# Layer-0 chunk pipeline of a three-layer CIN kernel rescheduled across group boundaries on all engines

A Trainium2 kernel in raw Bass, reviewed for correctness before it was run.

## The reference

~~~python
import numpy as np
import jax
import jax.numpy as jnp
def _softmax(x, axis=-1):
    return jax.nn.softmax(x, axis=axis)
def _gelu(x):
    return jax.nn.gelu(x, approximate=True)
def _silu(x):
    return jax.nn.silu(x)
def _sigmoid(x):
    return jax.nn.sigmoid(x)
def _layernorm(x, axis=-1, eps=1e-05):
    m = jnp.mean(x, axis=axis, keepdims=True)
    v = jnp.var(x, axis=axis, keepdims=True)
    return (x - m) / jnp.sqrt(v + eps)
def _scatter_add(tgt, idx, src, axis=0):
    return tgt.at[idx].add(src)
def _segment_sum(src, seg, n):
    return jax.ops.segment_sum(src, seg, n)
kernel_name = 'mk_rec_standalone_d1_rec_r8_11a73a'
def setup_inputs(seed: int=0):
    np.random.seed(seed)
    _w = jnp.asarray
    def _rec_inputs():
        import jax
        import jax.numpy as jnp
        _rk = jax.random.key(seed)
        r_x = -0.000611745 + 1.00059 * jax.random.normal(jax.random.fold_in(_rk, 1), (512, 39, 16), jnp.float32)
        return r_x
    r_x = _rec_inputs()
    def _L0_rec_setup():
        import jax, jax.numpy as jnp
        import numpy as np
        F0 = 39
        CIN_SIZES = [128, 128, 128]
        B, D = (512, 16)
        def _cin_forward(x, weights, biases):
            x0 = x
            xk = x
            fields = [F0] + CIN_SIZES
            outs = []
            for idx, s in enumerate(CIN_SIZES):
                fk = fields[idx]
                w = weights[idx].reshape(F0, fk, s)
                out = jnp.einsum('bid,bjd,ijs->bsd', x0, xk, w) + biases[idx][None, :, None]
                outs.append(out)
                xk = out
            res = jnp.concatenate(outs[1:], axis=1)
            return jnp.sum(res, axis=-1)
        key = jax.random.key(seed)
        ks = jax.random.split(key, 7)
        fields = [F0] + CIN_SIZES
        inp = {'x': jax.random.normal(ks[0], (B, F0, D), dtype=jnp.float32)}
        for i, s in enumerate(CIN_SIZES):
            m = fields[i] * F0
            inp[f'w{i}'] = jax.random.normal(ks[1 + 2 * i], (m, s), dtype=jnp.float32) * (2.0 / (m + s)) ** 0.5
            inp[f'b{i}'] = jax.random.normal(ks[2 + 2 * i], (s,), dtype=jnp.float32) * 0.02
        return inp
    _L0_rec_all = _L0_rec_setup()
    _L0_rec_in = {k: v for k, v in _L0_rec_all.items() if k in ('w0', 'b0', 'w1', 'b1', 'w2', 'b2')}
    del _L0_rec_all
    return {'r_x': r_x, 'L0_rec_w0': _L0_rec_in['w0'], 'L0_rec_b0': _L0_rec_in['b0'], 'L0_rec_w1': _L0_rec_in['w1'], 'L0_rec_b1': _L0_rec_in['b1'], 'L0_rec_w2': _L0_rec_in['w2'], 'L0_rec_b2': _L0_rec_in['b2']}
def reference(r_x, L0_rec_w0, L0_rec_b0, L0_rec_w1, L0_rec_b1, L0_rec_w2, L0_rec_b2):
    import jax
    import jax.numpy as jnp
    def _L0_rec_ref(x, w0, b0, w1, b1, w2, b2):
        import jax, jax.numpy as jnp
        import numpy as np
        F0 = 39
        CIN_SIZES = [128, 128, 128]
        B, D = (512, 16)
        def _cin_forward(x, weights, biases):
            x0 = x
            xk = x
            fields = [F0] + CIN_SIZES
            outs = []
            for idx, s in enumerate(CIN_SIZES):
                fk = fields[idx]
                w = weights[idx].reshape(F0, fk, s)
                out = jnp.einsum('bid,bjd,ijs->bsd', x0, xk, w) + biases[idx][None, :, None]
                outs.append(out)
                xk = out
            res = jnp.concatenate(outs[1:], axis=1)
            return jnp.sum(res, axis=-1)
        return _cin_forward(x, [w0, w1, w2], [b0, b1, b2])
    y = _L0_rec_ref(r_x, L0_rec_w0, L0_rec_b0, L0_rec_w1, L0_rec_b1, L0_rec_w2, L0_rec_b2)
    return y
_drawn_inputs = setup_inputs
def setup_inputs(seed=0):
    import zlib
    import numpy as np
    out = dict(_drawn_inputs(seed))
    spreads = {}
    factors = {'L0_rec_b0': 3.951}
    for name, (base, spread) in spreads.items():
        noise = np.random.default_rng([zlib.crc32(name.encode()), seed]).standard_normal(out[name].shape)
        drawn = base * np.exp(spread * noise) if base else spread * noise
        out[name] = jnp.asarray(drawn.astype(out[name].dtype))
    for name, factor in factors.items():
        out[name] = (out[name] * factor).astype(out[name].dtype)
    return out
~~~

## The kernel before

This version passed the check below.

~~~python
import concourse.bass as bass
from concourse import mybir
from contextlib import ExitStack
B, F, D, S = 512, 39, 16, 128
P = 128
N = B * D
NT = N // P
TG = 4
NG = NT // TG
GN = TG * P
BT = P // D
BG = TG * BT
PG = 2
SHIFTS = F // 2 + 1
SC = P // F
NCH = -(-SHIFTS // SC)
ROWS = [F * min(SC, SHIFTS - SC * c) for c in range(NCH)]
R = F * SC
XB = [(0, 4), (4, NCH)]
QI = 4
NQ = -(-F // QI)
WIDE = [min(QI, F - QI * k) for k in range(NQ)]
GQ = TG * NQ
VQ = [1, 3, 6, 8]
SQ = [0, 2, 4, 5, 7, 9]
NV, NS = len(VQ), len(SQ)
VOPS = QI * NV
ACC, SUM, RAW = 0, QI, 2 * QI
BIAS = RAW + WIDE[SQ[-1]]
SLOTS = BIAS + 1
ADDS = NS - 3
FOLD = 3
GC = F + 1
RING = 3
VBODY, SBODY = NV * TG * PG, NS * TG * PG
PAIRS_AT = {4 * c + 1: c for c in range(NCH)}
ROUND_AT = {4 * c + 4: c for c in range(NCH)}
SPLIT_AT = {4 * c + 6: c for c in range(NCH)}
LAYER0_AT = {4 * c + 9: c for c in range(NCH)}
H0_ROUND_AT, H0_SPLIT_AT = 35, 36
FOLD_AT = [3, 6, 8]
INTO_G_AT = 1
COPY_G_AT = 4
HB = B // 2
HG = NG // 2
W2S = NCH * GN // 512
LATE_AT = 12
def last_use(index, ring, body):
    bank = index % ring
    same = [j for j in range(index) if j % ring == bank]
    return same[-1] if same else max(j for j in range(body) if j % ring == bank) - body
def build(nc, xt2, xn, w0p, w0q, w1, w2, b0, b1, b2, mask, ident, out):
    f32 = mybir.dt.float32
    f32r = mybir.dt.float32r
    ALU = mybir.AluOpType
    ACT = mybir.ActivationFunctionType
    AX = mybir.AxisListType
    ctx = ExitStack()
    with ctx:
        def sb(name, shape, dt=f32):
            return ctx.enter_context(nc.sbuf_tensor(name, shape, dt))
        def pb(name):
            return ctx.enter_context(nc.psum_tensor(name, [P, 512], f32))
        def sem(name):
            return ctx.enter_context(nc.semaphore(name))
        w0h = sb("w0h", [R, NCH, S], f32r)
        w0l = sb("w0l", [R, NCH, S], f32r)
        wh = sb("wh", [P, F * S], f32r)
        wl = sb("wl", [P, F * S], f32r)
        xa = [sb(f"xa{p}", [R, GN]) for p in range(2)]
        xb = sb("xb", [P, NCH, GN])
        xg = [sb(f"xg{p}", [P, TG, F]) for p in range(2)]
        xs = [sb(f"xs{p}", [P, TG, 2, F]) for p in range(2)]
        zf = [sb(f"zf{p}", [R, GN]) for p in range(2)]
        zh = [sb(f"zh{p}", [R, GN], f32r) for p in range(2)]
        zl = [sb(f"zl{p}", [R, GN], f32r) for p in range(2)]
        h0h = [sb(f"h0h{p}", [P, GN], f32r) for p in range(2)]
        h0l = [sb(f"h0l{p}", [P, GN], f32r) for p in range(2)]
        prod = sb("prod", [P, NS - 1, QI * S])
        slots = [sb(f"slots{p}", [P, SLOTS, S]) for p in range(2)]
        h1 = sb("h1", [P, S])
        h1h = sb("h1h", [P, S], f32r)
        h1l = sb("h1l", [P, S], f32r)
        xblk = [sb(f"xblk{p}", [P, 2, GC, BT], f32r) for p in range(2)]
        gg = [sb(f"gg{p}", [P, GC, BG]) for p in range(2)]
        G = sb("G", [P, NG, GC, BG])
        b0c = sb("b0c", [P, 1])
        b2c = sb("b2c", [P, 1])
        b2d = sb("b2d", [P, 1])
        msk = sb("msk", [P, BT])
        idn = sb("idn", [P, P])
        one = sb("one", [P, 1])
        def staged(rows, g, n):
            return G[0:rows, g:g - (-n // (GC * BG)), :, :].rearrange("p g c b -> p (g c b)")[:, 0:n]
        w0a, w0b, w0f = (staged(R, g, NCH * S).rearrange("p (c s) -> p c s", c=NCH) for g in range(3))
        w1f = staged(P, NG + (-F * S // (GC * BG)), F * S)
        w2f = xb[:, :, :].rearrange("p c n -> p (c n)")
        y1s, y2s = (s[:, :, :].rearrange("p c s -> p (c s)")[:, 0:B] for s in slots)
        osb = prod
        bankv = [pb(f"bankv{n}") for n in range(RING)]
        banks = [pb(f"banks{n}") for n in range(RING)]
        bankh = pb("bankh")
        bankg = pb("bankg")
        s_const = sem("const_loaded")
        s_w0in = sem("w0_loaded")
        s_w1in = [sem(f"w1_loaded{k}") for k in range(0, NQ, 2)]
        s_w2in = [sem(f"w2_loaded{n}") for n in range(2)]
        s_x = [sem(f"x_loaded{p}") for p in range(2)]
        s_xp = [sem(f"x_pairs_loaded{n}") for n in range(len(XB))]
        s_w0 = sem("w0_split")
        s_wh = sem("w_rounded")
        s_wl = sem("w_split")
        s_b2 = sem("b2_scaled")
        s_z = sem("pairs_made")
        s_zh = sem("pairs_rounded")
        s_zl = sem("pairs_split")
        s_l0 = sem("pairs_used")
        s_h0h = sem("h0_rounded")
        s_h0l = sem("h0_split")
        s_t = sem("quad_ready")
        s_v = sem("products_added")
        s_s = sem("quad_multiplied")
        s_q = sem("products_summed")
        s_f = sem("tile_folded")
        s_xs = sem("x_split")
        s_xk = sem("blocks_ready")
        s_mk = sem("constants_ready")
        s_g = sem("g_ready")
        s_ge = sem("g_copied")
        s_gs = [sem(f"g_stored{p}") for p in range(2)]
        s_gh = sem("g_rounded")
        s_gl = sem("g_split")
        s_gu = sem("g_used")
        s_yc = sem("y_halves_copied")
        s_yt = sem("y_turned")
        s_yo = sem("y_copied")
        s_out = sem("y_stored")
        block = ctx.enter_context(nc.Block())
        def bodies(eng, body):
            body(0, True, False)
            with eng.Fori(1, NG // PG - 1) as r:
                body(r, False, False)
            body(NG // PG - 1, False, True)
        def turns(r):
            for p in range(PG):
                for q in range(TG):
                    g = r * PG + p
                    yield g, p, q, g * TG + q, p * TG + q
        def columns(k):
            return slice(QI * S * k, QI * S * k + S * WIDE[k])
        def w1_pair(k):
            return slice(QI * S * k, columns(min(k + 1, NQ - 1)).stop)
        @block.sync
        def _(sp):
            def load_pairs(col, p, n):
                x0 = xt2[0:F, bass.ds(col, GN)]
                lo, hi = XB[n]
                for s in range(SC):
                    if n == 0:
                        sp.dma_start(xa[p][s * F:(s + 1) * F, :], x0).then_inc(s_xp[n], 16)
                    m = min(hi, -(-(SHIFTS - s) // SC)) - lo
                    sp.dma_start(xb[s * F:(s + 1) * F, lo:lo + m, :],
                                 bass.AP(x0.tensor, x0.offset + (s + SC * lo) * N, [[N, F], [SC * N, m], [1, GN]])
                                 ).then_inc(s_xp[n], 16)
            def load_columns(tile, p):
                sp.dma_start(xg[p][:, :, :], xn[:, bass.ds(tile, TG), :]).then_inc(s_x[p], 16)
            load_pairs(0, 0, 0)
            load_pairs(0, 0, 1)
            load_columns(0, 0)
            for n, (lo, hi) in enumerate(XB):
                sp.wait_ge(s_z, hi)
                load_pairs(GN, 1, n)
            load_columns(TG, 1)
            def body(r, first, last):
                for p in range(PG):
                    g = r * PG + p
                    col, tile, before = (v if isinstance(v, int) else sp.snap(v)
                                         for v in ((g + 2) * GN, (g + 1) * TG, g - 1))
                    if not (first and p == 0):
                        if first:
                            sp.wait_ge(s_wl, NQ)
                        sp.wait_ge(s_ge, g * TG)
                        sp.dma_start(G[:, bass.ds(before, 1), :, :], gg[1 - p][:, :, :]).then_inc(s_gs[1 - p], 16)
                        if not (last and p == PG - 1):
                            load_columns(tile, 1 - p)
                    if not last:
                        for n, (lo, hi) in enumerate(XB):
                            sp.wait_ge(s_z, (g + 1) * NCH + hi)
                            load_pairs(col, p, n)
                    elif p == 0:
                        sp.wait_ge(s_z, NG * NCH)
                        sp.dma_start(w2f[:, 0:W2S * 512], w2[:, 0:W2S * 512]).then_inc(s_w2in[0], 16)
            bodies(sp, body)
            sp.wait_ge(s_wl, NQ + NQ - W2S)
            sp.dma_start(w2f[:, 0:F * S - W2S * 512], w2[:, W2S * 512:F * S]).then_inc(s_w2in[1], 16)
            sp.wait_ge(s_ge, NT)
            sp.dma_start(G[:, NG - 1:NG, :, :], gg[(NG - 1) % 2][:, :, :]).then_inc(s_gs[(NG - 1) % 2], 16)
            for bt in range(B // P):
                sp.wait_ge(s_yo, bt + 1)
                sp.dma_start(out[bt * P:(bt + 1) * P, :], osb[:, bt, 0:2 * S]).then_inc(s_out, 16)
            sp.wait_ge(s_out, 16 * (B // P))
        @block.scalar
        def _(act):
            act.dma_start(w0a, w0p).then_inc(s_w0in, 16)
            act.dma_start(w0b, w0q).then_inc(s_w0in, 16)
            act.dma_start(b0c[:, :], b0).then_inc(s_const, 16)
            act.dma_start(b2c[:, :], b2).then_inc(s_const, 16)
            for p in range(2):
                act.dma_start(slots[p][:, BIAS, :], b1.partition_broadcast(P)).then_inc(s_const, 16)
            act.dma_start(msk[:, :], mask).then_inc(s_const, 16)
            act.dma_start(idn[:, :], ident).then_inc(s_const, 16)
            for k in range(0, NQ, 2):
                act.dma_start(w1f[:, w1_pair(k)], w1[:, w1_pair(k)]).then_inc(s_w1in[k // 2], 16)
            def round_pairs(g, c, p):
                e = (p + c) % 2
                act.wait_ge(s_z, g * NCH + (c + 1))
                if not (isinstance(g, int) and g == 0 and c < 2):
                    act.wait_ge(s_l0, g * NCH + (c - 1))
                nc.scalar.activation(zh[e][0:ROWS[c], :], zf[e][0:ROWS[c], :], ACT.Copy).then_inc(s_zh, 1)
            def round_h0(g, p):
                act.wait_ge(s_l0, (g + 1) * NCH)
                nc.scalar.activation(h0h[p][:, :], bankh[:, :], ACT.Identity,
                                     bias=b0c[:, 0:1]).then_inc(s_h0h, 1)
            def copy_g(t, ti):
                q, p = ti % TG, ti // TG % 2
                act.wait_ge(s_g, t + 1)
                nc.scalar.activation(gg[p][:, :, q * BT:(q + 1) * BT],
                                     bankg[:, 0:GC * BT].rearrange("p (c b) -> p c b", b=BT),
                                     ACT.Copy).then_inc(s_ge, 1)
            act.wait_ge(s_const, 16 * 6)
            nc.scalar.mul(b2d[:, :], b2c[:, :], float(D)).then_inc(s_b2, 1)
            act.wait_ge(s_w0, 1)
            nc.scalar.activation(w0h[:, :, :], w0f, ACT.Copy).then_inc(s_w0, 1)
            for c in range(NCH):
                round_pairs(0, c, 0)
            for k in range(NQ):
                if k == 4:
                    round_h0(0, 0)
                act.wait_ge(s_w1in[k // 2], 16)
                nc.scalar.activation(wh[:, columns(k)], w1f[:, columns(k)], ACT.Copy).then_inc(s_wh, 1)
            def body(r, first, last):
                for g, p, q, t, ti in turns(r):
                    if q == 0:
                        act.wait_ge(s_x[p], (r + 1) * 16)
                    for k in range(NQ):
                        u = q * NQ + k
                        if k in SQ:
                            n = SQ.index(k)
                            act.wait_ge(s_t, g * GQ + (u + 1))
                            if n == 0 and not (first and ti == 0):
                                act.wait_ge(s_v, t * VOPS + (QI - VOPS))
                            elif n < NS - 1 and not (first and ti == 0):
                                act.wait_ge(s_q, t * ADDS + (max(n - 1, 1) - ADDS))
                            elif n == NS - 1 and not (first and ti < 2):
                                act.wait_ge(s_f, t * FOLD + (1 - 2 * FOLD))
                            bank = banks[(ti * NS + n) % RING]
                            for m in range(WIDE[k]):
                                i = QI * k + m
                                to = prod[:, n, m * S:(m + 1) * S] if n < NS - 1 else slots[ti % 2][:, RAW + m, :]
                                a = nc.scalar.activation(to, bank[:, m * S:(m + 1) * S], ACT.Copy,
                                                         scale=xg[p][:, q, i:i + 1])
                            a.then_inc(s_s, 1)
                        if not (last and p == PG - 1):
                            if u in ROUND_AT:
                                round_pairs(g + 1, ROUND_AT[u], 1 - p)
                            if u == H0_ROUND_AT:
                                round_h0(g + 1, 1 - p)
                        if k == COPY_G_AT and not (first and ti < 2):
                            if q == 2 and not first:
                                act.wait_ge(s_gs[p], r * 16)
                            copy_g(t - 2, (ti - 2) % (TG * PG))
            bodies(act, body)
            def round_w2(k):
                if k == 0:
                    act.wait_ge(s_t, NG * GQ)
                    act.wait_ge(s_w2in[0], 16)
                if k == W2S:
                    act.wait_ge(s_w2in[1], 16)
                c = columns(k)
                c0 = c.start if k < W2S else c.start - W2S * 512
                nc.scalar.activation(wh[:, c], w2f[:, c0:c0 + c.stop - c.start], ACT.Copy).then_inc(s_wh, 1)
            round_w2(0)
            copy_g(NT - 2, TG * PG - 2)
            for h in range(2):
                if h == 1:
                    act.wait_ge(s_gs[0], 16 * (NG // 2))
                    act.wait_ge(s_gs[1], 16 * (NG // 2))
                elif h == 0:
                    act.wait_ge(s_gs[0], 16 * (HG // 2))
                    act.wait_ge(s_gs[1], 16 * (HG // 2))
                for i in range(F):
                    if h == 0 and i % QI == QI - 2 and i // QI + 1 < NQ:
                        round_w2(i // QI + 1)
                    m = h * F + i
                    if m >= 4:
                        act.wait_ge(s_gu, m - 3)
                    nc.scalar.activation(
                        h0h[m // 2 % 2][:, m % 2 * HB:(m % 2 + 1) * HB].rearrange("p (g b) -> p g b", b=BG),
                        G[:, h * HG:(h + 1) * HG, i, :], ACT.Copy).then_inc(s_gh, 1)
                    if h == 0 and i == LATE_AT + 2:
                        copy_g(NT - 1, TG * PG - 1)
                    if h == 1 and i == 4:
                        act.wait_ge(s_b2, 1)
                        nc.scalar.activation(y1s.rearrange("p (g b) -> p g b", b=BG), G[:, :, F, :],
                                             ACT.Copy).then_inc(s_yc, 1)
                        nc.scalar.activation(y2s[:, 0:HB], bankv[0][:, 0:HB], ACT.Identity,
                                             bias=b2d[:, 0:1]).then_inc(s_yc, 1)
            act.wait_ge(s_gu, 2 * F)
            nc.scalar.activation(y2s[:, HB:B], bankv[1][:, 0:HB], ACT.Identity,
                                 bias=b2d[:, 0:1]).then_inc(s_yc, 1)
        @block.vector
        def _(dve):
            def pairs(g, c, p):
                e = (p + c) % 2
                if not (isinstance(g, int) and g == 0 and c < 2):
                    dve.wait_ge(s_zl, g * NCH + (c - 1))
                nc.vector.tensor_tensor(zf[e][0:ROWS[c], :], xa[p][0:ROWS[c], :], xb[0:ROWS[c], c, :],
                                        ALU.mult).then_inc(s_z, 1)
            def split_h0(g, p):
                dve.wait_ge(s_h0h, g + 1)
                nc.vector.scalar_tensor_tensor(out=h0l[p][:, :], in0=bankh[:, :], scalar=b0c[:, 0:1],
                                               in1=h0h[p][:, :].bitcast(f32), op0=ALU.add,
                                               op1=ALU.subtract).then_inc(s_h0l, 1)
            def fold(t, a, step):
                if step == 0:
                    dve.wait_ge(s_s, (t + 1) * NS)
                    dve.wait_ge(s_q, (t + 1) * ADDS)
                    dve.wait_ge(s_v, (t + 1) * VOPS)
                    if isinstance(t, int) and t == NT - 1:
                        dve.wait_ge(s_f, t * FOLD)
                    nc.vector.tensor_reduce(h1[:, :], slots[a][:, :, :].rearrange("p c s -> p s c"),
                                            AX.X, ALU.add).then_inc(s_f, 1)
                elif step == 1:
                    dve.wait_ge(s_f, t * FOLD + 1)
                    if not (isinstance(t, int) and t == 0):
                        dve.wait_ge(s_g, t)
                    nc.vector.tensor_copy(h1h[:, :], h1[:, :]).then_inc(s_f, 1)
                else:
                    dve.wait_ge(s_f, t * FOLD + 2)
                    nc.vector.tensor_tensor(h1l[:, :], h1[:, :], h1h[:, :].bitcast(f32),
                                            ALU.subtract).then_inc(s_f, 1)
            dve.wait_ge(s_w0in, 32)
            nc.vector.tensor_tensor(w0f, w0a, w0b, ALU.add).then_inc(s_w0, 1)
            for c in range(NCH):
                for n, (lo, hi) in enumerate(XB):
                    if c == lo:
                        dve.wait_ge(s_xp[n], 16 * SC * (2 - n))
                pairs(0, c, 0)
                if c == 0:
                    dve.wait_ge(s_w0, 2)
                    nc.vector.tensor_tensor(w0l[:, :, :], w0f, w0h[:, :, :].bitcast(f32),
                                            ALU.subtract).then_inc(s_w0, 1)
            dve.wait_ge(s_const, 16 * 6)
            for k in range(NQ):
                if k == 4:
                    split_h0(0, 0)
                dve.wait_ge(s_wh, k + 1)
                nc.vector.tensor_tensor(wl[:, columns(k)], w1f[:, columns(k)], wh[:, columns(k)].bitcast(f32),
                                        ALU.subtract).then_inc(s_wl, 1)
            def body(r, first, last):
                for g, p, q, t, ti in turns(r):
                    a = ti % 2
                    if q == 0:
                        dve.wait_ge(s_x[p], (r + 1) * 16)
                    for k in range(NQ):
                        u = q * NQ + k
                        if k in VQ:
                            n = VQ.index(k)
                            dve.wait_ge(s_t, g * GQ + (u + 1))
                            if n == 0:
                                dve.wait_ge(s_s, t * NS + 1)
                            for m in range(QI):
                                i = QI * k + m
                                if n:
                                    dve.wait_ge(s_v, t * VOPS + (QI * (n - 1) + m + 1))
                                part = slots[a][:, ACC + m, :]
                                nc.vector.scalar_tensor_tensor(
                                    out=part, in0=bankv[(ti * NV + n) % RING][:, m * S:(m + 1) * S],
                                    scalar=xg[p][:, q, i:i + 1],
                                    in1=part if n else prod[:, 0, m * S:(m + 1) * S],
                                    op0=ALU.mult, op1=ALU.add).then_inc(s_v, 1)
                        if not (last and p == PG - 1):
                            if u in PAIRS_AT:
                                c = PAIRS_AT[u]
                                for n, (lo, hi) in enumerate(XB):
                                    if c == lo:
                                        dve.wait_ge(s_xp[n], (g + 2) * 16 * SC * (2 - n))
                                pairs(g + 1, c, 1 - p)
                            if u == H0_SPLIT_AT:
                                split_h0(g + 1, 1 - p)
                        if k in FOLD_AT and not (first and ti == 0):
                            fold(t - 1, 1 - a, FOLD_AT.index(k))
            bodies(dve, body)
            for step in range(FOLD):
                fold(NT - 1, (NT - 1) % 2, step)
            for h in range(2):
                for i in range(F):
                    m = h * F + i
                    dve.wait_ge(s_gh, m + 1)
                    hi = h0h[m // 2 % 2][:, m % 2 * HB:(m % 2 + 1) * HB].rearrange("p (g b) -> p g b", b=BG)
                    lo = h0l[m // 2 % 2][:, m % 2 * HB:(m % 2 + 1) * HB].rearrange("p (g b) -> p g b", b=BG)
                    nc.vector.tensor_tensor(lo, G[:, h * HG:(h + 1) * HG, i, :], hi.bitcast(f32),
                                            ALU.subtract).then_inc(s_gl, 1)
            for bt in range(B // P):
                dve.wait_ge(s_yt, bt + 1)
                nc.vector.tensor_copy(osb[:, bt, 0:2 * S], banks[bt % 2][:, 0:2 * S]).then_inc(s_yo, 1)
        @block.gpsimd
        def _(pool):
            for p in range(2):
                nc.gpsimd.memset(xblk[p][:, :, :, :].bitcast(f32), 0.0).then_inc(s_mk, 1)
            nc.gpsimd.memset(one[:, :], 1.0).then_inc(s_mk, 1)
            pool.wait_ge(s_mk, 3)
            pool.wait_ge(s_const, 16 * 6)
            for p in range(2):
                nc.gpsimd.tensor_copy(xblk[p][:, 0, F, :], msk[:, :]).then_inc(s_mk, 1)
            def split_pairs(g, c, p):
                e = (p + c) % 2
                pool.wait_ge(s_zh, g * NCH + (c + 1))
                nc.gpsimd.tensor_tensor(zl[e][0:ROWS[c], :], zf[e][0:ROWS[c], :],
                                        zh[e][0:ROWS[c], :].bitcast(f32), ALU.subtract).then_inc(s_zl, 1)
            for c in range(NCH):
                split_pairs(0, c, 0)
            def body(r, first, last):
                for g, p, q, t, ti in turns(r):
                    a = ti % 2
                    sums = slots[a][:, SUM:SUM + QI, :].rearrange("p c s -> p (c s)")
                    if q == 0:
                        pool.wait_ge(s_x[p], (r + 1) * 16)
                        nc.gpsimd.tensor_tensor(xs[p][:, :, 0, :].bitcast(f32r), xg[p][:, :, :],
                                                one[:, :].unsqueeze(2).broadcast_to([P, TG, F]),
                                                ALU.mult).then_inc(s_xs, 1)
                        pool.wait_ge(s_xs, 2 * g + 1)
                        nc.gpsimd.tensor_tensor(xs[p][:, :, 1, :], xg[p][:, :, :], xs[p][:, :, 0, :],
                                                ALU.subtract).then_inc(s_xs, 1)
                        pool.wait_ge(s_xs, 2 * g + 2)
                    for k in range(NQ):
                        u = q * NQ + k
                        if k in SQ and 2 <= SQ.index(k) < NS - 1:
                            n = SQ.index(k)
                            pool.wait_ge(s_s, t * NS + (n + 1))
                            if n == 2:
                                if not (first and ti < 2):
                                    pool.wait_ge(s_f, t * FOLD + (1 - 2 * FOLD))
                                nc.gpsimd.tensor_tensor(sums, prod[:, 1, :], prod[:, 2, :],
                                                        ALU.add).then_inc(s_q, 1)
                            else:
                                pool.wait_ge(s_q, t * ADDS + (n - 2))
                                nc.gpsimd.tensor_tensor(sums, sums, prod[:, n, :], ALU.add).then_inc(s_q, 1)
                        if u in SPLIT_AT and not (last and p == PG - 1):
                            split_pairs(g + 1, SPLIT_AT[u], 1 - p)
                        if k == 3:
                            if first and ti < 2:
                                pool.wait_ge(s_mk, 5)
                            else:
                                pool.wait_ge(s_g, t - 1)
                            nc.gpsimd.tensor_tensor(
                                xblk[a][:, :, 0:F, :], xs[p][:, q, :, :].unsqueeze(3).broadcast_to([P, 2, F, BT]),
                                msk[:, :].unsqueeze(1).unsqueeze(1).broadcast_to([P, 2, F, BT]),
                                ALU.mult).then_inc(s_xk, 1)
            bodies(pool, body)
            for k in range(NQ):
                pool.wait_ge(s_wh, NQ + k + 1)
                c = columns(k)
                c0 = c.start if k < W2S else c.start - W2S * 512
                nc.gpsimd.tensor_tensor(wl[:, c], w2f[:, c0:c0 + c.stop - c.start], wh[:, c].bitcast(f32),
                                        ALU.subtract).then_inc(s_wl, 1)
        @block.tensor
        def _(pe):
            def product(o, ah, al, bh, bl, start=True, stop=True):
                nc.tensor.matmul(o, ah, bh, start=start, stop=False)
                nc.tensor.matmul(o, ah, bl, start=False, stop=False)
                return nc.tensor.matmul(o, al, bh, start=False, stop=stop)
            def layer0(g, c, p):
                n, e = ROWS[c], (p + c) % 2
                pe.wait_ge(s_zl, g * NCH + (c + 1))
                product(bankh[:, :], w0h[0:n, c, :], w0l[0:n, c, :], zh[e][0:n, :], zl[e][0:n, :],
                        start=(c == 0), stop=(c == NCH - 1)).then_inc(s_l0, 1)
            def into_g(t, a):
                pe.wait_ge(s_f, (t + 1) * FOLD)
                pe.wait_ge(s_xk, t + 1)
                if not (isinstance(t, int) and t == 0):
                    pe.wait_ge(s_ge, t)
                product(bankg[:, 0:GC * BT], h1h[:, :], h1l[:, :],
                        xblk[a][:, 0, :, :].rearrange("p c b -> p (c b)"),
                        xblk[a][:, 1, :, :].rearrange("p c b -> p (c b)")).then_inc(s_g, 1)
            pe.wait_ge(s_w0, 3)
            for c in range(NCH):
                layer0(0, c, 0)
            def body(r, first, last):
                for g, p, q, t, ti in turns(r):
                    for k in range(NQ):
                        u = q * NQ + k
                        if u == 0:
                            pe.wait_ge(s_h0l, g + 1)
                        if first and ti == 0:
                            pe.wait_ge(s_wl, k + 1)
                        if k in VQ:
                            index = ti * NV + VQ.index(k)
                            before = last_use(index, RING, VBODY)
                            if not (first and before < 0):
                                pe.wait_ge(s_v, t * VOPS + QI * (before + 1 - ti * NV))
                            bank = bankv[index % RING]
                        else:
                            index = ti * NS + SQ.index(k)
                            before = last_use(index, RING, SBODY)
                            if not (first and before < 0):
                                pe.wait_ge(s_s, t * NS + (before + 1 - ti * NS))
                            bank = banks[index % RING]
                        columns_q = slice(q * P, (q + 1) * P)
                        product(bank[:, 0:S * WIDE[k]], h0h[p][:, columns_q], h0l[p][:, columns_q],
                                wh[:, columns(k)], wl[:, columns(k)]).then_inc(s_t, 1)
                        if u in LAYER0_AT and not (last and p == PG - 1):
                            if LAYER0_AT[u] == 0:
                                pe.wait_ge(s_h0l, g + 1)
                            layer0(g + 1, LAYER0_AT[u], 1 - p)
                        if k == INTO_G_AT and not (first and ti < 2):
                            into_g(t - 2, ti % 2)
            bodies(pe, body)
            into_g(NT - 2, NT % 2)
            for h in range(2):
                for i in range(F):
                    m = h * F + i
                    if h == 0 and i % QI == 0:
                        pe.wait_ge(s_wl, NQ + i // QI + 1)
                    pe.wait_ge(s_gl, m + 1)
                    bs = slice(m % 2 * HB, (m % 2 + 1) * HB)
                    product(bankv[h][:, 0:HB], wh[:, i * S:(i + 1) * S], wl[:, i * S:(i + 1) * S],
                            h0h[m // 2 % 2][:, bs], h0l[m // 2 % 2][:, bs],
                            start=(i == 0), stop=(i == F - 1)).then_inc(s_gu, 1)
                    if h == 0 and i == LATE_AT:
                        into_g(NT - 1, (NT - 1) % 2)
            for bt in range(B // P):
                if bt == 0:
                    pe.wait_ge(s_yc, 2)
                if bt * P == HB:
                    pe.wait_ge(s_yc, 3)
                if bt >= 2:
                    pe.wait_ge(s_yo, bt - 1)
                nc.tensor.transpose(banks[bt % 2][:, 0:S], y1s[:, bt * P:(bt + 1) * P], idn[:, :])
                nc.tensor.transpose(banks[bt % 2][:, S:2 * S], y2s[:, bt * P:(bt + 1) * P],
                                    idn[:, :]).then_inc(s_yt, 1)
def kernel(r_x, L0_rec_w0, L0_rec_b0, L0_rec_w1, L0_rec_b1, L0_rec_w2, L0_rec_b2):
    import numpy as np
    import concourse.bacc as bacc
    from concourse.bass_utils import run_bass_kernel_spmd
    x = np.asarray(r_x)
    xt = x.transpose(1, 0, 2).reshape(F, N)
    w0 = np.asarray(L0_rec_w0).reshape(F, F, S)
    w0p = np.zeros((R, NCH, S), w0.dtype)
    w0q = np.zeros((R, NCH, S), w0.dtype)
    i = np.arange(F)
    for k in range(SHIFTS):
        c, r = divmod(k, SC)
        w0p[r * F:(r + 1) * F, c] = w0[i, (i + k) % F]
        if k:
            w0q[r * F:(r + 1) * F, c] = w0[(i + k) % F, i]
    arrays = {
        "xt2": np.concatenate([xt, xt[:SC * NCH]], axis=0),
        "xn": x.reshape(NT, BT, F, D).transpose(1, 3, 0, 2).reshape(P, NT, F),
        "w0p": w0p,
        "w0q": w0q,
        "w1": np.asarray(L0_rec_w1).reshape(F, S, S).transpose(1, 0, 2).reshape(S, F * S),
        "w2": np.asarray(L0_rec_w2).reshape(F, S, S).transpose(1, 0, 2).reshape(S, F * S),
        "b0": np.asarray(L0_rec_b0).reshape(S, 1),
        "b1": np.asarray(L0_rec_b1).reshape(S),
        "b2": np.asarray(L0_rec_b2).reshape(S, 1),
        "mask": np.kron(np.eye(BT, dtype=np.float32), np.ones((D, 1), np.float32)),
        "ident": np.eye(P, dtype=np.float32),
    }
    nc = bacc.Bacc("TRN2", target_bir_lowering=False, num_devices=1)
    ins, args = {}, []
    for name, a in arrays.items():
        ins[f"in_{name}"] = np.ascontiguousarray(a)
        args.append(nc.dram_tensor(f"in_{name}", a.shape, mybir.dt.from_np(a.dtype), kind="ExternalInput").ap())
    args.append(nc.dram_tensor("out_y", (B, 2 * S), mybir.dt.float32, kind="ExternalOutput").ap())
    build(nc, *args)
    r = run_bass_kernel_spmd(nc, [ins], core_ids=[0])
    return r.results[0]["out_y"]
~~~

## The change

Each group of four tiles also prepares the next group's layer-0 input in seven chunks: DVE forms pair products, ACT rounds them, Pool takes the remainder and PE accumulates. The change describes this schedule by one start offset per step (`PAIRS_U`, `ROUND_U`, `SPLIT_U`, `LAYER0_U`) and a common spacing. An offset may be negative, in which case that chunk is issued near the end of the group before, and for group 1 in the preamble. The chain therefore starts earlier, so rounding can begin at step 0 of a group and the layer-0 output is ready sooner.

~~~diff
--- before.py
+++ after.py
@@ -32,13 +32,14 @@
 FOLD = 3
 GC = F + 1
 RING = 3
 VBODY, SBODY = NV * TG * PG, NS * TG * PG
-PAIRS_AT = {4 * c + 1: c for c in range(NCH)}
-ROUND_AT = {4 * c + 4: c for c in range(NCH)}
-SPLIT_AT = {4 * c + 6: c for c in range(NCH)}
-LAYER0_AT = {4 * c + 9: c for c in range(NCH)}
-H0_ROUND_AT, H0_SPLIT_AT = 35, 36
+PAIRS_U, ROUND_U, SPLIT_U, LAYER0_U, SPACE = -3, 0, 3, 8, 4
+def chunk_steps(u0):
+    return {(u0 + SPACE * c) % GQ: (c, 1 if u0 + SPACE * c >= 0 else 2) for c in range(NCH)}
+def early(u0):
+    return [c for c in range(NCH) if u0 + SPACE * c < 0]
+H0_ROUND_AT, H0_SPLIT_AT = 34, 36
 FOLD_AT = [3, 6, 8]
 INTO_G_AT = 1
 COPY_G_AT = 4
 HB = B // 2
@@ -232,8 +233,10 @@
             act.wait_ge(s_w0, 1)
             nc.scalar.activation(w0h[:, :, :], w0f, ACT.Copy).then_inc(s_w0, 1)
             for c in range(NCH):
                 round_pairs(0, c, 0)
+            for c in early(ROUND_U):
+                round_pairs(1, c, 1)
             for k in range(NQ):
                 if k == 4:
                     round_h0(0, 0)
                 act.wait_ge(s_w1in[k // 2], 16)
@@ -259,13 +262,13 @@
                                 to = prod[:, n, m * S:(m + 1) * S] if n < NS - 1 else slots[ti % 2][:, RAW + m, :]
                                 a = nc.scalar.activation(to, bank[:, m * S:(m + 1) * S], ACT.Copy,
                                                          scale=xg[p][:, q, i:i + 1])
                             a.then_inc(s_s, 1)
-                        if not (last and p == PG - 1):
-                            if u in ROUND_AT:
-                                round_pairs(g + 1, ROUND_AT[u], 1 - p)
-                            if u == H0_ROUND_AT:
-                                round_h0(g + 1, 1 - p)
+                        c, ahead = chunk_steps(ROUND_U).get(u, (0, 0))
+                        if ahead and not (last and p + ahead >= PG):
+                            round_pairs(g + ahead, c, (p + ahead) % 2)
+                        if u == H0_ROUND_AT and not (last and p == PG - 1):
+                            round_h0(g + 1, 1 - p)
                         if k == COPY_G_AT and not (first and ti < 2):
                             if q == 2 and not first:
                                 act.wait_ge(s_gs[p], r * 16)
                             copy_g(t - 2, (ti - 2) % (TG * PG))
@@ -311,8 +314,11 @@
         @block.vector
         def _(dve):
             def pairs(g, c, p):
                 e = (p + c) % 2
+                for n, (lo, hi) in enumerate(XB):
+                    if c == lo:
+                        dve.wait_ge(s_xp[n], (g + 1) * 16 * SC * (2 - n))
                 if not (isinstance(g, int) and g == 0 and c < 2):
                     dve.wait_ge(s_zl, g * NCH + (c - 1))
                 nc.vector.tensor_tensor(zf[e][0:ROWS[c], :], xa[p][0:ROWS[c], :], xb[0:ROWS[c], c, :],
                                         ALU.mult).then_inc(s_z, 1)
@@ -341,18 +347,18 @@
                                             ALU.subtract).then_inc(s_f, 1)
             dve.wait_ge(s_w0in, 32)
             nc.vector.tensor_tensor(w0f, w0a, w0b, ALU.add).then_inc(s_w0, 1)
             for c in range(NCH):
-                for n, (lo, hi) in enumerate(XB):
-                    if c == lo:
-                        dve.wait_ge(s_xp[n], 16 * SC * (2 - n))
                 pairs(0, c, 0)
                 if c == 0:
                     dve.wait_ge(s_w0, 2)
                     nc.vector.tensor_tensor(w0l[:, :, :], w0f, w0h[:, :, :].bitcast(f32),
                                             ALU.subtract).then_inc(s_w0, 1)
             dve.wait_ge(s_const, 16 * 6)
             for k in range(NQ):
+                if k == 5:
+                    for c in early(PAIRS_U):
+                        pairs(1, c, 1)
                 if k == 4:
                     split_h0(0, 0)
                 dve.wait_ge(s_wh, k + 1)
                 nc.vector.tensor_tensor(wl[:, columns(k)], w1f[:, columns(k)], wh[:, columns(k)].bitcast(f32),
@@ -378,17 +384,13 @@
                                     out=part, in0=bankv[(ti * NV + n) % RING][:, m * S:(m + 1) * S],
                                     scalar=xg[p][:, q, i:i + 1],
                                     in1=part if n else prod[:, 0, m * S:(m + 1) * S],
                                     op0=ALU.mult, op1=ALU.add).then_inc(s_v, 1)
-                        if not (last and p == PG - 1):
-                            if u in PAIRS_AT:
-                                c = PAIRS_AT[u]
-                                for n, (lo, hi) in enumerate(XB):
-                                    if c == lo:
-                                        dve.wait_ge(s_xp[n], (g + 2) * 16 * SC * (2 - n))
-                                pairs(g + 1, c, 1 - p)
-                            if u == H0_SPLIT_AT:
-                                split_h0(g + 1, 1 - p)
+                        c, ahead = chunk_steps(PAIRS_U).get(u, (0, 0))
+                        if ahead and not (last and p + ahead >= PG):
+                            pairs(g + ahead, c, (p + ahead) % 2)
+                        if u == H0_SPLIT_AT and not (last and p == PG - 1):
+                            split_h0(g + 1, 1 - p)
                         if k in FOLD_AT and not (first and ti == 0):
                             fold(t - 1, 1 - a, FOLD_AT.index(k))
             bodies(dve, body)
             for step in range(FOLD):
@@ -419,8 +421,10 @@
                 nc.gpsimd.tensor_tensor(zl[e][0:ROWS[c], :], zf[e][0:ROWS[c], :],
                                         zh[e][0:ROWS[c], :].bitcast(f32), ALU.subtract).then_inc(s_zl, 1)
             for c in range(NCH):
                 split_pairs(0, c, 0)
+            for c in early(SPLIT_U):
+                split_pairs(1, c, 1)
             def body(r, first, last):
                 for g, p, q, t, ti in turns(r):
                     a = ti % 2
                     sums = slots[a][:, SUM:SUM + QI, :].rearrange("p c s -> p (c s)")
@@ -445,10 +449,11 @@
                                                         ALU.add).then_inc(s_q, 1)
                             else:
                                 pool.wait_ge(s_q, t * ADDS + (n - 2))
                                 nc.gpsimd.tensor_tensor(sums, sums, prod[:, n, :], ALU.add).then_inc(s_q, 1)
-                        if u in SPLIT_AT and not (last and p == PG - 1):
-                            split_pairs(g + 1, SPLIT_AT[u], 1 - p)
+                        c, ahead = chunk_steps(SPLIT_U).get(u, (0, 0))
+                        if ahead and not (last and p + ahead >= PG):
+                            split_pairs(g + ahead, c, (p + ahead) % 2)
                         if k == 3:
                             if first and ti < 2:
                                 pool.wait_ge(s_mk, 5)
                             else:
@@ -508,12 +513,13 @@
                             bank = banks[index % RING]
                         columns_q = slice(q * P, (q + 1) * P)
                         product(bank[:, 0:S * WIDE[k]], h0h[p][:, columns_q], h0l[p][:, columns_q],
                                 wh[:, columns(k)], wl[:, columns(k)]).then_inc(s_t, 1)
-                        if u in LAYER0_AT and not (last and p == PG - 1):
-                            if LAYER0_AT[u] == 0:
+                        c, ahead = chunk_steps(LAYER0_U).get(u, (0, 0))
+                        if ahead and not (last and p + ahead >= PG):
+                            if c == 0:
                                 pe.wait_ge(s_h0l, g + 1)
-                            layer0(g + 1, LAYER0_AT[u], 1 - p)
+                            layer0(g + ahead, c, (p + ahead) % 2)
                         if k == INTO_G_AT and not (first and ti < 2):
                             into_g(t - 2, ti % 2)
             bodies(pe, body)
             into_g(NT - 2, NT % 2)
~~~

## The check

The check is the build for the chip, then a run in the instruction-level simulator with its race detector on. The run must end, and the outputs must be finite and agree with the reference within bounds. The ways it can end:

A. it passes
B. a data race: two accesses to the same memory (SBUF, PSUM or DRAM) that nothing orders, a PSUM bank conflict among them
C. a semaphore race: a wait that different increments can meet, or an increment or clear that is not ordered with a wait and can change what the wait sees
D. deadlock or hang: instructions wait on each other for ever, whether the build finds the cycle, the simulator stops, or the run times out
E. NaN or inf turns up in an output or on the way
F. wrong values: finite, but they differ from the reference by more than the check allows
G. a read of memory that was never written or still holds another tile's data, or an access out of bounds
H. the build refuses the kernel: no space, an operand or instruction that the hardware rules do not allow, or a check of the builder such as low-precision accumulation
I. the chip stops the program with an error

## The review, before the run

**Schedule in numbers.** GQ = 40 and NCH = 7.
- Pairs: c=0 at u=37 with `ahead` 2, then c=1..6 at u=1,5,…,21.
- Rounds are at 0..24, splits at 3..27, layer 0 at 8..32. Only `early(PAIRS_U)` is non-empty: [0].
- Group 1 chunk 0 comes from the preamble (`if k == 5`). Group g+2 chunk 0 comes from u=37 of group g.
- The guard `last and p + ahead >= PG` drops groups 16 and 17 only. `s_z` therefore rises strictly in chunk order and ends at 112, which SP awaits before loading `w2f` over `xb`.

**`zf`, parity and reuse.** With j = 7g+c, e=(p+c)%2 equals j%2 because 7 is odd. `pairs` waits `s_zl >= j-1`, so split j-2 is done, and that split had waited for round j-2. For the preamble call this is `s_zl >= 6`, and chunk 5 is the previous owner of `zf[1]`. Safe.

**`zh`/`zl`.** A round waits `s_l0 >= j-1`. The split waits for the round, so its write to `zl` is also ordered after PE's read of j-2. Safe.

**`xa`/`xb` with the earlier read.** SP loads group g+2 after `s_z >= (g+1)*NCH + hi`. Groups up to g are then finished, which frees `xa[p]`, and chunks lo..hi of g+1 have been read from `xb`.
- The early read waits `s_xp[0] >= (g+3)*96` in the new group numbering. Six DMAs of 16 per group make 96, so only complete loads can meet it.
- The next n=0 load waits for chunk 3 of g+2, so it cannot add to the semaphore while this wait is pending. `s_xp[1]` follows the same pattern with 48.

**SP progress before u=37.** In iteration g, SP waits `s_ge >= 4g` (ACT u=14), chunk 3 (DVE u=9) and chunk 6 (DVE u=21). None depends on DVE u=37. In the preamble SP waits only for `s_z` 4 and 7, both before the early call. The `s_wl >= NQ` wait comes later, at p=1. No cycle.

**Least trusted place: round(c) on ACT at u=4c.** It waits for layer 0 of chunk c-2, which PE issues at the same u=4c. Before, PE had a three-step lead.
- That layer 0 needs Pool's split at u=4c-5, whose adds need ACT products no later than 4c-5 and round c-2 at ACT u=4c-8.
- At PE u=8 the V bank needs the DVE quad at u=1. At u=12 the S bank needs ACT u=7. At u=16 the V bank needs DVE u=8, which lies behind pairs(2) and hence split(0) at Pool u=3.
- At u=20 the S bank needs ACT u=15. The preceding PE u=18 needs DVE u=11, behind pairs(3) and split(1) at Pool u=7. At u=24 the preceding PE u=23 needs DVE u=16, behind pairs(4), split(2) at Pool u=11 and ACT u=8.
- `into_g` at PE u=11, 21 and 31 needs folds finished by DVE at k=8 of the tile before, and `copy_g` from ACT of the tile before.
- Every edge goes to an earlier step or to the same PE step, whose quad is issued without needing that round. No cycle.

**`bankh`, `h0h`, `h0l`.** Layer 0 ends at PE u=32, ACT rounds at u=34 behind `s_l0 >= 7(g+2)`, and DVE splits at u=36 behind `s_h0h`. PE's next chunk 0 waits `s_h0l >= g+1`, so no two engines meet in that bank. `h0h[1-p]` was last read by PE in group g-1, which ACT's `s_t` waits in group g cover.

**Group crossing.** Round 0 at u=0 needs pairs from the previous group's u=37 and layer 0 chunk 5 from its u=28. Both precede it. `first`, `Fori(1, 7)` and `last` use the same formulas, with register expressions of the same form as before.

**Shapes, numerics, tail.** Operands, row counts and accumulation order are unchanged. `bankh` still gets `start` on c=0 and `stop` on c=6. Tail waits use unchanged totals.

Chances: A 93%, B 2%, C 1%, D 2%, E 0.3%, F 0.7%, G 0.5%, H 0.4%, I 0.1%.

Forecast: A

## The result

The version passed the check.

## Which parts matter

Each of these was run through the same check:

- the change without its part at lines 315 to 347 (from `if not (isinstance(g, int) and g == 0 and c < 2):`) of the kernel before: failed with a data race ("RaceCondition: Single-core race (core 0) / READ(xa1) without proper synchronization with prior op WRITE(xa1) that updates x_pairs_loaded0 to 112, but this READ only waited on x_pairs_loaded0 >= 96. The prior op is SDMA packets on HWDGE queue of SP (qSPDynamicHW) engines 0,1,2,3,4,5,6,7,8,9,10,11,12 (#10 on engine 0). / Prior Instruction I-63 :  SP DMACopy wait:S[pairs_made]>=4 out=[dt.float32@xa1_set:[[512, 39], [1, 512]]] in=[dt.float32@in_xt2_set+512:[[8192, 39], [1, 512]]] queue=qSPDynamicHW mode=Copy oob_is_err=True cce_op=AluOpType.bypass single_pac")

## Why

The riskiest part is the first read of freshly loaded input at a new, earlier place. `early(PAIRS_U)` is `[0]`, so DVE now runs `pairs(1, 0, 1)` in the preamble at `if k == 5`, and in the loop it forms chunk 0 of group g+2 at u=37 of group g. The change moves the load wait into `pairs` itself: `dve.wait_ge(s_xp[n], (g + 1) * 16 * SC * (2 - n))`. With SC = 3, the first half of a group's load is six DMAs, or 96, so group 1 waits for 192 and group g+2 for 96(g+3).

The run without this part shows it for the preamble call; that run left no load wait at any `pairs` call after group 0's. The read of `xa1` had then waited only for `x_pairs_loaded0 >= 96`, which is group 0's load. The first DMA of group 1 takes the semaphore to 112, and nothing ordered it before the read. The first reader of `xa[1]` in DVE code order is the preamble call, so the race lies there. The old body had kept its own copy of the wait beside its call, and a new call site would not have inherited it.

Overwriting is ordered the other way. SP loads group g+2 after `sp.wait_ge(s_z, (g + 1) * NCH + hi)`. For the first half that is chunk 3 of group g+1, formed at DVE u=9 of group g, so the load is issued well before the u=37 read needs it. By then all of group g has been read from `xa[p]`, and chunks 0..3 of group g+1 have been read from `xb`. The next load of that half waits for chunk 3 of group g+2, so it cannot lift `s_xp[0]` early.

The two-deep `zf`, `zh`, `zl` rings survive because NCH = 7 is odd. With j = 7g + c, `e = (p + c) % 2` is the parity of j across groups too. `dve.wait_ge(s_zl, g * NCH + (c - 1))` means chunk j-2 has been split. `act.wait_ge(s_l0, g * NCH + (c - 1))` means PE has consumed it. A slip such as keeping `1 - p` for `ahead` = 2 would have picked the other `xa` and the other slot; not run.

The tightest schedule is between ACT and PE. In ACT code order, round c at u=4c waits, for c of 2 or more, for layer 0 of chunk c-2 of the same group. In PE code order that layer 0 stands right after the product of u=4c. PE reaches it because the banks its products need by then were released by ACT and DVE at earlier steps, and Pool's split for it is at u=4c-5. Had that layer 0 been placed behind a PE product whose bank only a later ACT step releases, the two engines would have waited on each other; not run.

The tail counts close. `not (last and p + ahead >= PG)` drops only groups 16 and 17. All 16 groups still get seven chunks, `s_z` ends at 112, and SP's `sp.wait_ge(s_z, NG * NCH)` before loading `w2f` over `xb` is met only after the last pair product.

`bankh` passes from PE (u=32) to ACT (u=34, behind `s_l0`), to DVE (u=36, behind `s_h0h`), and back to PE behind `s_h0l`. The last of these is written `pe.wait_ge(s_h0l, g + 1)`, which fits layer 0 running one group ahead, as it does here with `LAYER0_U` = 8. A negative `LAYER0_U` would make `ahead` 2 and need a count one higher; not run.

Only one part was left out in a run. That the offsets, the guard and the parity expression are right is read from the code. No timing is shown, so whether the new schedule is faster is not settled.

## On a chip

A simulator pass does not show that the earlier chain saves time on a chip. The SBUF page of the Trainium skill says that a Vector instruction with two SBUF inputs and a GpSimd instruction that reads SBUF contend for a shared port, the one that starts first blocking the other until it ends; `pairs` and the Pool splits are such instructions and now meet at other steps. No hardware run or timing is shown.

## The review in hindsight

The forecast was right. Two steps decided it. The first was counting the load semaphore for the early read: "The early read waits `s_xp[0] >= (g+3)*96` in the new group numbering", together with the check that the next load cannot add to it while the wait is pending. The run with that part left out shows the load wait in `pairs` to be load-bearing at the preamble call; it reports nothing about the u=37 read. The second was tracing the lost three-step lead between ACT's rounds and PE's layer 0, bank by bank.

There are two small gaps. The number 192 for the preamble call was never written out, although that call is where the left-out wait raced. The group crossing was worked for round 0 only. Round 1 at u=4 needs layer 0 of chunk 6 from u=32 of the group before, which also precedes it, so the conclusion stands.

## What to carry to other kernels

When a software pipeline starts a stage earlier or adds a prologue call, list every wait that sat beside the old call site and check that each new call site has it with its own group's count. Putting the wait inside the helper, indexed by the helper's own group, gives every call site that wait with its own count; the overwriting side, the waits left at call sites and the order of engines still have to be checked. Here, in the run without it, the call was covered only by the wait for the previous group's load and raced with its own group's first DMA.
